# A change to a kernel

A Trainium2 kernel in Tile for eight cores. Each change is traced through the code before it is run; then its result is given, and at the end why.

## The inputs

From the reference program:

~~~python
kernel_name = 'mk_adj_resnorm_d2_adj_r2_b83687'
~~~

The reference program's inputs, by name, type and shape, before any split over the cores:

~~~text
x: bfloat16 [16, 512, 128]
adj: bfloat16 [16, 512, 512]
L0_gnn_w_se: bfloat16 [3, 128]
L0_gnn_b_se: bfloat16 [3]
L0_gnn_conv1_w: bfloat16 [128, 128, 1]
L0_gnn_bn1_g: bfloat16 [128]
L0_gnn_bn1_b: bfloat16 [128]
L0_gnn_bn1_m: bfloat16 [128]
L0_gnn_bn1_v: bfloat16 [128]
L0_gnn_conv2_w: bfloat16 [128, 128, 17]
L0_gnn_bn2_g: bfloat16 [128]
L0_gnn_bn2_b: bfloat16 [128]
L0_gnn_bn2_m: bfloat16 [128]
L0_gnn_bn2_v: bfloat16 [128]
L0_gnn_w_msg: bfloat16 [128, 128]
L0_gnn_b_msg: bfloat16 [128]
L0_gnn_w_ih: bfloat16 [384, 256]
L0_gnn_b_ih: bfloat16 [384]
L0_gnn_w_hh: bfloat16 [384, 128]
L0_gnn_b_hh: bfloat16 [384]
L1_gnn_W: bfloat16 [128, 128]
L1_gnn_bW: bfloat16 [128]
L1_gnn_wai: bfloat16 [1, 128]
L1_gnn_bai: bfloat16 [1]
L1_gnn_waj: bfloat16 [1, 128]
L1_gnn_baj: bfloat16 [1]
~~~

## The kernel

This version passes the check below.

~~~python
import concourse.tile as tile
from concourse import bass, mybir
from concourse.libnrt import ArmIdentity, fabric_of
AF = mybir.ActivationFunctionType
OP = mybir.AluOpType
ET = mybir.EngineType
BF = mybir.dt.bfloat16
I16 = mybir.dt.int16
F32 = mybir.dt.float32
F32R = mybir.dt.float32r
ALL = ("core_a", "core_b", "hbm")
NB, N, D, TAPS, PAD = 2, 512, 128, 17, 8
MASK_NEG, SINK_NEG = -9000000000000000.0, -1000000000.0
def input_shard_spec():
    return {"x": (ALL, None, None), "adj": (ALL, None, None)}
class Bank:
    def __init__(self, shape, dt, name):
        self.shape, self.dt, self.name = shape, dt, name
        self.users, self.ap, self.spare = 0, None, 0
class Step:
    def __init__(self, ways, reads, writes, bias, lag):
        self.tilt, self.hold, self.pick = 0, 0, -1
        self.ways, self.reads, self.writes, self.bias, self.lag = ways, reads, writes, bias, lag
        self.eng, self.cost, self.fn = ways[0]
        self.deps, self.succ = {}, []
        self.banks = [k for k in reads if isinstance(k, Bank)]
class Plan:
    LAT = {("PE", "PE"): 0, ("V", "V"): 127, ("A", "A"): 142, ("G", "G"): 98, ("G", "V"): 80, ("V", "G"): 190, ("V", "A"): 128,
           ("A", "V"): 152, ("A", "G"): 70, ("V", "PE"): 150, ("A", "PE"): 155}
    def __init__(self):
        self.steps, self.seen_w, self.seen_r, self.bias = [], {}, {}, 0
    def add(self, ways, reads=(), writes=(), lag=0):
        s = Step(ways, list(reads), list(writes), self.bias, lag)
        for k in s.reads:
            for w in self.seen_w.get(k, ()):
                s.deps[w] = True
        for k in s.writes:
            for r in self.seen_r.get(k, ()):
                s.deps[r] = True
            if isinstance(k, Bank):
                for w in self.seen_w.get(k, ()):
                    s.deps[w] = True
        for k in s.reads:
            self.seen_r.setdefault(k, []).append(s)
        for k in s.writes:
            if isinstance(k, Bank):
                self.seen_w[k] = [s]
                self.seen_r[k] = []
            else:
                self.seen_w.setdefault(k, []).append(s)
        for k in set(s.reads + s.writes):
            if isinstance(k, Bank):
                k.users += 1
        s.deps.pop(s, None)
        self.steps.append(s)
        return s
    def lat(self, a, b):
        return a.lag + self.LAT.get((a, b), 200 if a == "PE" else 170 if b == "PE" else 140)
    def order(self, arrivals, engine_free):
        steps = self.steps
        for s in steps:
            s.succ = []
        for s in steps:
            for d in s.deps:
                d.succ.append(s)
        for s in reversed(steps):
            s.rank = s.cost + max([s.lag + self.LAT.get((s.eng, t.eng), 150) + t.rank for t in s.succ], default=0)
        for s in steps:
            s.prio = s.rank + s.bias + s.tilt
            s.at = {}
            s.base = max([arrivals[k] for k in s.reads if k in arrivals], default=0)
            s.left = len(s.deps)
        left = {}
        for s in steps:
            for k in set(s.reads + s.writes):
                if isinstance(k, Bank):
                    left[k] = left.get(k, 0) + 1
        free_at, banks, where, ticks, reader = dict(engine_free), [0] * 8, {}, {}, {}
        todo = [s for s in steps if not s.left]
        out, end_all = [], 0
        while todo:
            best = None
            for s in todo:
                need = [k for k in s.writes if isinstance(k, Bank) and k not in where]
                t0 = 0
                if need:
                    ok = [b for b in banks if b is not None]
                    if len(ok) <= max(k.spare for k in need):
                        continue
                    t0 = min(ok)
                way = None
                for w in s.ways if s.pick < 0 else s.ways[s.pick:s.pick + 1]:
                    t = max(t0, s.base, s.at.get(w[0], 0), free_at[w[0]])
                    for k in s.banks:
                        if k in reader and reader[k][0] != w[0]:
                            t = max(t, reader[k][1] + 140)
                    if way is None or t + w[1] < way[0] + way[1][1]:
                        way = (t, w)
                key = (way[0] + s.hold, -s.prio)
                if best is None or key < best[0]:
                    best = (key, s, need, way)
            assert best, "no bank can be freed"
            _, s, need, (t, w) = best
            got = []
            for k in need:
                i = min((b, i) for i, b in enumerate(banks) if b is not None)[1]
                banks[i] = None
                where[k] = i
                got.append((k, i))
            cost = w[1]
            if w[0] == "PE":
                tick = int((t + 1906) // 3413)
                cost *= 1.0 if ticks.get(tick - 1, 0) > 1570 else 1.62
                ticks[tick] = ticks.get(tick, 0) + w[1]
            end = t + cost
            free_at[w[0]] = end
            for k in s.banks:
                if k not in reader or reader[k][1] < end:
                    reader[k] = (w[0], end)
            end_all = max(end_all, end)
            out.append((s, w, t, got))
            todo.remove(s)
            for u in s.succ:
                for x in u.ways:
                    u.at[x[0]] = max(u.at.get(x[0], 0), end + s.lag + self.LAT.get((w[0], x[0]), 200 if w[0] == "PE" else 170 if x[0] == "PE" else 140))
                u.left -= 1
                if not u.left:
                    todo.append(u)
            for k in set(s.reads + s.writes):
                if isinstance(k, Bank):
                    left[k] -= 1
                    if not left[k]:
                        banks[where[k]] = end + 190
        assert len(out) == len(steps), "unplaced steps"
        return end_all, out
    def emit(self, order, alloc):
        for s, w, t, got in order:
            for k, i in got:
                k.ap = alloc(k, i)
            w[2]()
GH = "nmpT{}"
YH = "n{}"
GATE = (0, 0)
ONE_S = (1, 1)
ADD_M = (1, 1)
HALF = (1, 1)
ON_PE = (0, 1)
BIAS_Z = (0, 1)
SPLIT_Y = (0, 0)
TILT = []
HOLD = []
PICK = []
GATHERS = [[(0, 4)], [(0, 2), (2, 4)]]
def kernel(tc, ins, outs):
    nc = tc.nc
    V, S, T, G = nc.vector, nc.scalar, nc.tensor, nc.gpsimd
    out = outs[0]
    PIECES = 3
    with tc.sbuf_pool(name="const", bufs=1) as cp, tc.psum_pool(name="banks", bufs=1) as pp:
        def const(shape, dt, name):
            return cp.tile(shape, dt, name=name)
        land = const([128, 8, NB, 512], BF, "land")
        with tc.collective(replica_groups=[list(range(8))], shared_outs=[land[:]], sems=PIECES) as cc, \
                tc.manual_schedule():
            body(tc, nc, V, S, T, G, ins, out, const, pp, land, cc)
def body(tc, nc, V, S, T, G, ins, out, const, pp, land, cc):
    idle = const([128, 512], BF, "idle")
    V.memset(idle[:], 0.0)
    ident = const([128, 128], BF, "ident")
    ones = const([128, 128], BF, "ones")
    V.memset(ones[:], 1.0)
    G.affine_select(out=ident[:], in_=ones[:], compare_op=OP.is_equal, fill=0.0, base=0,
                    pattern=[[-1, 128]], channel_multiplier=1)
    xN = const([128, NB, 4, D], BF, "xN")
    wse = const([3, D], BF, "wse")
    vB = const([4, D], BF, "vB")
    vD = const([4, D], BF, "vD")
    vC = const([9, D], BF, "vC")
    c1N = const([128, D], BF, "c1N")
    c2N = const([128, D * TAPS], BF, "c2N")
    adjN = const([128, NB, 4, N], BF, "adjN")
    wihN = const([128, 3, 2 * D], BF, "wihN")
    whhN = const([128, 3, D], BF, "whhN")
    wmN = const([128, D], BF, "wmN")
    WN = const([128, D], BF, "WN")
    bmrow = const([128, D], BF, "bmrow")
    bab = const([128, 2], BF, "bab")
    V.memset(bmrow[:], 0.0)
    V.memset(bab[:], 0.0)
    ld = nc.sync.dma_start
    bnv = ["bn1_v", "bn2_v", "bn1_g", "bn2_g", "bn1_m", "bn2_m", "bn1_b", "bn2_b"]
    def tokens(src):
        return src.rearrange("(h p k) d -> p h k d", h=2, k=2)
    def tiles(dst):
        return dst.rearrange("p (h k) d -> p h k d", h=2)
    def row(q, t, i, name):
        q(out=t[i:i + 1, :], in_=ins["L0_gnn_" + name][None, :])
    ld(out=tiles(xN[:, 0]), in_=tokens(ins["x"][0]))
    ld(out=wse[:], in_=ins["L0_gnn_w_se"][:, :])
    ld(out=tiles(xN[:, 1]), in_=tokens(ins["x"][1]))
    ld(out=tiles(adjN[:, 0]), in_=tokens(ins["adj"][0]))
    for i in range(3):
        row(ld, vB, i, bnv[i])
    row(G.dma_start, vB, 3, bnv[3])
    ld(out=c1N[:], in_=ins["L0_gnn_conv1_w"].rearrange("o i k -> o (i k)"))
    ld(out=c2N[:], in_=ins["L0_gnn_conv2_w"].rearrange("o i k -> o (i k)"))
    ld(out=wmN[:], in_=ins["L0_gnn_w_msg"][:, :])
    ld(out=bmrow[0:1], in_=ins["L0_gnn_b_msg"][None, :])
    ld(out=wihN[:], in_=ins["L0_gnn_w_ih"].rearrange("(g p) i -> p g i", p=128))
    ld(out=whhN[:], in_=ins["L0_gnn_w_hh"].rearrange("(g p) i -> p g i", p=128))
    ld(out=tiles(adjN[:, 1]), in_=tokens(ins["adj"][1]))
    ld(out=WN[:], in_=ins["L1_gnn_W"][:, :])
    for i in range(4):
        row(G.dma_start, vD, i, bnv[4 + i])
    nhalf = const([128, 4], F32, "nhalf")
    V.memset(nhalf[:], -0.5)
    warm = const([128, 4], F32, "warm")
    S.activation(warm[:], nhalf[:], AF.Exp)
    share = const([128, 128], BF, "share")
    V.memset(share[:], 1.0 / 128)
    root = const([128, 2], BF, "root")
    V.memset(root[0:64], 0.07177734375 / 64)
    V.memset(root[64:128], ((4e-5 * D) ** 0.5 - 0.07177734375) / 64)
    Wrep = const([128, 96], BF, "Wrep")
    V.memset(Wrep[:], 0.0)
    hpad = const([128, NB, 2, 266], BF, "hpad")
    V.memset(hpad[:, :, :, 0:4], 0.0)
    V.memset(hpad[:, :, :, 260:], 0.0)
    zS = [const([128, 4, 129], BF, f"zS{b}") for b in range(NB)]
    wide = [const([128, 4, N + 1], F32, f"wd{b}") for b in range(NB)]
    R = [const([96, 512], F32R, f"R{b}") for b in range(NB)]
    L = [const([96, 512], F32R, f"L{b}") for b in range(NB)]
    for b in range(NB):
        V.memset(zS[b][:, :, 128:129], 1.0)
        V.memset(wide[b][:, :, 512:513], -SINK_NEG)
        if not b:
            V.memset(R[b][32:64].bitcast(F32), -1.0)
            V.memset(L[b][0:32].bitcast(F32), -1.0)
    cen = const([128, 128], BF, "cen")
    cenm = const([128, 128], BF, "cenm")
    plan = Plan()
    def dcost(n, x=1.0):
        return 65 + n / 0.96 / x
    def acost(n, aps=0, sb=0):
        return (93 if sb else 51) + 0.833 * n + 93 * aps
    def dve(n, fn, r, w, x=1.0):
        plan.add([("V", dcost(n, x), fn)], r, w)
    def act(n, fn, r, w, aps=0, sb=0):
        plan.add([("A", acost(n, aps, sb), fn)], r, w)
    def pool(cost, fn, r, w, lag=0):
        plan.add([("G", cost, fn)], r, w, lag)
    def pe(n, fn, r, w):
        plan.add([("PE", 0.514 * n, fn)], r, w)
    def evac(n, dst, src, r, w, x=1.0):
        plan.add([("V", dcost(n, x), lambda: V.tensor_copy(dst, src())), ("A", acost(n), lambda: S.copy(dst, src()))], r, w)
    def either(n, fn, r, w, x=1.0):
        plan.add([("V", dcost(n, x), lambda: fn(V)), ("G", (2.2 if x > 1 else 2.4) * n + 30, lambda: fn(G))], r, w)
    def mm(bank, sub, lhsT, rhs, start, stop, n, r):
        pe(n, lambda: T.matmul(sub(bank.ap), lhsT=lhsT, rhs=rhs, start=start, stop=stop, skip_group_check=True),
           r, [bank])
    def load_vc():
        for k, (dst, src) in enumerate(((vC[0:3, :], ins["L0_gnn_b_ih"].rearrange("(g p) -> g p", p=128)),
                                        (vC[3:6, :], ins["L0_gnn_b_hh"].rearrange("(g p) -> g p", p=128)),
                                        (vC[6:7, :], ins["L1_gnn_wai"][:, :]), (vC[7:8, :], ins["L1_gnn_waj"][:, :]),
                                        (vC[8:9, :], ins["L1_gnn_bW"][None, :]), (bab[0:1, 0:1], ins["L1_gnn_bai"][None, :]),
                                        (bab[0:1, 1:2], ins["L1_gnn_baj"][None, :]))):
            pool(500, lambda dst=dst, src=src: G.dma_start(out=dst, in_=src), [], ["vC" if k < 5 else "bab"], 2000)
    def stay_warm():
        for k in range(4):
            p = Bank([128, 512], F32, f"warm{k}")
            p.spare = 2
            mm(p, whole, idle[:, 0:128], idle[:], True, True, 512, ["warm"])
    def warm_up():
        p = Bank([128, 512], F32, "warmps")
        for k in range(4):
            mm(p, whole, idle[:, 0:128], idle[:], True, True, 512, [])
    whole = lambda ap: ap[:]
    xT = [const([128, 512], BF, f"xT{b}") for b in range(NB)]
    msg = [const([128, 4, 128], BF, f"msg{b}") for b in range(NB)]
    wmT = const([128, 128], BF, "wmT")
    def tposes(bank, srcs, r, n=128, k=128):
        def go():
            for i, s in enumerate(srcs):
                T.transpose(bank.ap[:, i] if len(srcs) > 1 else bank.ap[:], s, ident[0:k, 0:k])
        pe(n * len(srcs), go, r, [bank])
    def x_front(b):
        p = Bank([128, 4, 128], BF, f"xTp{b}")
        tposes(p, [xN[:, b, j] for j in range(4)], [f"x{b}"])
        evac(512, xT[b][:], lambda: p.ap[:].rearrange("p j q -> p (j q)"), [p], [f"xT{b}"], 2)
    def wse_prep():
        p = Bank([128, 3], BF, "wsep")
        tposes(p, [wse[:]], ["wse"], 3, 3)
        dve(9, lambda: V.tensor_copy(Wrep[:].rearrange("c (k w) -> c k w", w=32)[:, :, 0:3],
                                     p.ap[:].unsqueeze(1).broadcast_to([128, 3, 3])), [p], ["Wrep"])
    def sim(b):
        p2 = Bank([96, 512], F32, f"SS{b}")
        if ONE_S[b]:
            p = p2
        else:
            p = Bank([64, 512], F32, f"S{b}")
            mm(p, whole, Wrep[:, 0:64], xT[b][:], True, True, 512, ["Wrep", f"xT{b}"])
        mm(p2, whole, Wrep[:], xT[b][:], True, True, 512, ["Wrep", f"xT{b}"])
        h = 0.5 ** 0.5
        act(512, lambda: S.activation(R[b][0:32], p.ap[0:32], AF.Square, scale=h), [p], [f"RL{b}"])
        act(512, lambda: S.activation(L[b][32:64], p.ap[32:64], AF.Square, scale=h), [p], [f"RL{b}"])
        evac(512, R[b][64:96], lambda: p2.ap[64:96], [p2], [f"RL{b}"])
        evac(512, L[b][64:96], lambda: p2.ap[64:96], [p2], [f"RL{b}"])
    def wm_prep():
        p = Bank([128, 128], BF, "wmp")
        tposes(p, [wmN[:]], ["wm"])
        evac(128, wmT[:], lambda: p.ap[:], [p], ["wmT"], 2)
    bmb = const([128, 128], BF, "bmb")
    def bm_prep():
        p = Bank([128, 128], F32, "bmp")
        mm(p, whole, ones[:], bmrow[:], True, True, 128, ["bm"])
        evac(128, bmb[:], lambda: p.ap[:], [p], ["bmb"])
    def message(b):
        p = Bank([128, 4, 128], F32, f"msgp{b}")
        def go():
            if not ADD_M[b]:
                T.matmul(p.ap[:], lhsT=ones[:], rhs=bmrow[:].unsqueeze(1).broadcast_to([128, 4, 128]),
                         start=True, stop=False, skip_group_check=True)
            for j in range(4):
                T.matmul(p.ap[:, j], lhsT=xT[b][:, 128 * j:128 * j + 128], rhs=wmT[:], start=(ADD_M[b] and j == 0),
                         stop=(j == 3), skip_group_check=True)
        if ADD_M[b]:
            pe(512, go, ["wmT", f"xT{b}"], [p])
            pre = const([128, 4, 128], BF, f"pre{b}")
            dve(512, lambda: V.tensor_tensor(pre[:], p.ap[:], bmb[:].unsqueeze(1).broadcast_to([128, 4, 128]), OP.add),
                [p, "bmb"], [f"pre{b}"])
            plan.add([("V", dcost(512, 4), lambda: V.tensor_scalar(msg[b][:], pre[:], 0.0, None, OP.max)),
                      ("A", acost(512, 0, 1), lambda: S.activation(msg[b][:], pre[:], AF.Relu))], [f"pre{b}"], [f"msg{b}"])
        else:
            pe(1044, go, ["bm", "wmT", f"xT{b}"], [p])
            plan.add([("A", acost(512), lambda: S.activation(msg[b][:], p.ap[:], AF.Relu)),
                      ("V", dcost(512), lambda: V.tensor_scalar(msg[b][:], p.ap[:], 0.0, None, OP.max))], [p], [f"msg{b}"])
    nmpT = [const([128, 512], BF, f"nmpT{b}") for b in range(NB)]
    def nmp(b):
        pn = Bank([128, 512], F32, f"pn{b}")
        for h in range(2):
            pa = Bank([128, 2, 4, 128], BF, f"pa{b}{h}")
            pa.spare = 3
            for i in range(2):
                def go(i=i, pa=pa, h=h):
                    for j in range(4):
                        T.transpose(pa.ap[:, i, j], adjN[:, b, j].rearrange("p (h q k) -> p h k q", h=2, k=2)[:, h, i],
                                    ident[:])
                pe(512, go, [f"adj{b}"], [pa])
            for i in range(2):
                jm = 2 * h + i
                p = Bank([128, 512], F32, f"pe{b}{jm}")
                p.spare = 1
                e = const([128, 512], BF, f"E{b}{jm}")
                a = const([128, 512], BF, f"A{b}{jm}")
                mm(p, whole, L[b][:, 128 * jm:128 * jm + 128], R[b][:], True, True, 512, [f"RL{b}"])
                act(512, lambda e=e, p=p: S.activation(e[:], p.ap[:], AF.Exp, scale=2.0), [p], [f"E{b}{jm}"])
                dve(512, lambda e=e, a=a, pa=pa, i=i: V.tensor_tensor(
                    a[:], e[:], pa.ap[:, i].rearrange("q j p -> q (j p)"), OP.mult), [f"E{b}{jm}", pa], [f"A{b}{jm}"], 2)
                mm(pn, whole, msg[b][:, jm], a[:], jm == 0, jm == 3, 512, [f"msg{b}", f"A{b}{jm}"])
        evac(512, nmpT[b][:], lambda: pn.ap[:], [pn], [f"nmpT{b}"])
    w1T = const([128, 128], BF, "w1T")
    w2T = const([128, TAPS, 128], BF, "w2T")
    sc = const([128, 2], F32, "sc")
    bi = const([128, 2], F32, "bi")
    tb = const([128, 2], F32, "tb")
    rs = const([128, 2], F32, "rs")
    rs2 = const([128, 2], F32, "rs2")
    cols = const([128, 4], F32, "cols")
    cold = const([128, 4], F32, "cold")
    dg2 = const([128, 128], BF, "dg2")
    def conv_prep():
        p = Bank([128, 4], BF, "vBp")
        tposes(p, [vB[:]], ["vB"], 4, 4)
        dve(8, lambda: V.tensor_copy(cols[:, 0:4], p.ap[:]), [p], ["cols"])
        dve(8, lambda: V.tensor_scalar(rs[:], cols[:, 0:2], 1e-5, None, OP.add), ["cols"], ["rs"])
        pool(664, lambda: G.tensor_tensor(rs2[:], rs[:], nhalf[:, 0:2], OP.pow), ["rs"], ["rs2"])
        dve(8, lambda: V.tensor_tensor(sc[:], cols[:, 2:4], rs2[:], OP.mult), ["rs2", "cols"], ["sc"])
        dve(128, lambda: V.tensor_scalar(dg2[:], ident[:], sc[:, 1:2], None, OP.mult), ["sc"], ["dg2"])
        pd = Bank([128, 4], BF, "vDp")
        tposes(pd, [vD[:]], ["vD"], 4, 4)
        dve(8, lambda: V.tensor_copy(cold[:], pd.ap[:]), [pd], ["cold"])
        dve(8, lambda: V.tensor_tensor(tb[:], cold[:, 0:2], sc[:], OP.mult), ["sc", "cold"], ["tb"])
        dve(8, lambda: V.tensor_tensor(bi[:], cold[:, 2:4], tb[:], OP.subtract), ["tb", "cold"], ["bi"])
        p1 = Bank([128, 128], BF, "w1p")
        tposes(p1, [c1N[:]], ["c1"])
        evac(128, w1T[:], lambda: p1.ap[:], [p1], ["w1T"], 2)
        c2v = c2N[:].rearrange("o (i k) -> o k i", k=TAPS)
        for k0 in range(0, TAPS, 4):
            kn = min(4, TAPS - k0)
            pw = Bank([128, 4, 128], F32, f"w2p{k0}")
            def go(p=pw, k0=k0, kn=kn):
                for k in range(kn):
                    T.matmul(p.ap[:, k], lhsT=c2v[:, k0 + k], rhs=dg2[:], start=(k == 0), stop=True,
                             skip_group_check=True)
            pe(128 * kn, go, ["c2", "dg2"], [pw])
            evac(128 * kn, w2T[:, k0:k0 + kn], lambda p=pw, kn=kn: p.ap[:, 0:kn], [pw], [f"w2T{k0 // 4}"])
        taps = w2T[:, 0:16].rearrange("i (a two) o -> i two a o", two=2)
        either(1024, lambda o: o.tensor_tensor(wsum[:], taps[:, 0], taps[:, 1], OP.add), [f"w2T{k}" for k in range(4)], ["wsum"], 2)
    xcT = [const([128, 512], BF, f"xcT{b}") for b in range(NB)]
    wsum = const([128, 8, 128], BF, "wsum")
    PARTS = [[(0, 256), (256, 512)] if HALF[b] else [(0, 512)] for b in range(NB)]
    def conv(b):
        p = Bank([128, 512], F32, f"c1{b}")
        mm(p, whole, w1T[:], xT[b][:], True, True, 512, ["w1T", f"xT{b}"])
        act(512, lambda: S.activation(hpad[:, b, :, 4:260].rearrange("c k (h p) -> c k h p", h=2),
                                      p.ap[:].rearrange("c (h k p) -> c k h p", h=2, k=2), AF.Relu,
                                      bias=bi[:, 0:1], scale=sc[:, 0:1]), [p, "bi", "sc"], [f"h{b}"], 2)
        ev, od = hpad[:, b, 0], hpad[:, b, 1]
        mix = const([128, 264], BF, f"mix{b}")
        either(264, lambda o: o.tensor_tensor(mix[:], od[:, 0:264], ev[:, 1:265], OP.add), [f"h{b}"], [f"mix{b}"], 2)
        pe_, po_ = Bank([128, 257], F32, f"ce{b}"), Bank([128, 256], F32, f"co{b}")
        for a in range(9):
            mm(pe_, whole, w2T[:, 2 * a], ev[:, a:a + 257], a == 0, a == 8, 257, [f"w2T{a // 2}", f"h{b}"])
        for a in range(8):
            mm(po_, whole, w2T[:, 2 * a + 1], od[:, a:a + 256], a == 0, a == 7, 256, [f"w2T{a // 2}", f"h{b}"])
        eS = const([128, 257], F32, f"eS{b}")
        evac(257, eS[:], lambda: pe_.ap[:], [pe_], [f"eS{b}"])
        ue, to = [const([128, 256], F32, f"{nm}{b}") for nm in ("ue", "to")]
        dve(256, lambda: V.tensor_tensor(to[:], po_.ap[:], eS[:, 1:257], OP.add), [po_, f"eS{b}"], [f"to{b}"])
        dve(256, lambda: V.tensor_tensor(ue[:], po_.ap[:], eS[:, 0:256], OP.add), [po_, f"eS{b}"], [f"ue{b}"])
        hp = lambda ap: ap.rearrange("d (h p) -> d h p", h=2)
        xk = xT[b][:].rearrange("d (h k p) -> d k h p", h=2, k=2)
        ck = xcT[b][:].rearrange("d (h k p) -> d k h p", h=2, k=2)
        ve, t2, vo = const([128, 256], BF, f"ve{b}"), const([128, 256], F32, f"t2{b}"), const([128, 256], BF, f"vo{b}")
        either(256, lambda o: o.tensor_tensor(t2[:].rearrange("d (h p) -> d h p", h=2), xk[:, 1], hp(to[:]), OP.subtract),
               [f"to{b}", f"xT{b}"], [f"t2{b}"])
        either(256, lambda o: o.tensor_tensor(hp(ve[:]), xk[:, 0], hp(ue[:]), OP.add), [f"ue{b}", f"xT{b}"], [f"ve{b}"])
        every = [f"xcT{b}{t}" for t in range(len(PARTS[b]))]
        plan.add([("V", dcost(256, 4) + 63, lambda: V.tensor_scalar(ck[:, 0], hp(ve[:]), bi[:, 1:2], 0.0, OP.add, OP.max)),
                  ("A", acost(256, 1, 1), lambda: S.activation(ck[:, 0], hp(ve[:]), AF.Relu, bias=bi[:, 1:2]))],
                 [f"ve{b}", "bi"], every)
        for t, (lo, hi) in enumerate(PARTS[b]):
            conv_part(b, t, lo // 2, hi // 2, mix, t2, vo, ck)
    def conv_part(b, t, lo, hi, mix, t2, vo, ck):
        n = hi - lo
        q = Bank([128, n], F32, f"cs{b}{t}")
        for a in range(9):
            lhsT, key = (wsum[:, a], "wsum") if a < 8 else (w2T[:, 16], "w2T4")
            mm(q, whole, lhsT, mix[:, a + lo:a + hi], a == 0, a == 8, n, [key, f"mix{b}"])
        dve(n + 64, lambda: V.scalar_tensor_tensor(vo[:, lo:hi], q.ap[:], bi[:, 1:2], t2[:, lo:hi], OP.add, OP.add),
            [q, "bi", f"t2{b}"], [f"vo{b}{t}"])
        dst = ck[:, 1, lo // 128:hi // 128]
        src = vo[:, lo:hi].rearrange("d (h p) -> d h p", p=128)
        plan.add([("V", dcost(n, 4), lambda: V.tensor_scalar(dst, src, 0.0, None, OP.max)),
                  ("A", acost(n, 0, 1), lambda: S.activation(dst, src, AF.Relu))], [f"vo{b}{t}"], [f"xcT{b}{t}"])
    wihT = const([128, 2, 3, 128], BF, "wihT")
    whhT = const([128, 3, 128], BF, "whhT")
    WT = const([128, 128], BF, "WT")
    vi8 = const([128, 1], BF, "vi8")
    vj8 = const([128, 128], BF, "vj8")
    vj2 = const([128, 128], BF, "vj2")
    C8 = const([128, 1], F32, "C8")
    bWb = const([128, 128], BF, "bWb")
    bWrep = const([128, 128], BF, "bWrep")
    Cc = const([128, 1], F32, "Cc")
    cab = const([128, 2], F32, "cab")
    brz0 = const([128, 2], F32, "brz0")
    brz = const([128, 2], F32, "brz")
    bn = const([128, 2], F32, "bn")
    cb = const([128, 9], BF, "cb")
    def gate_prep():
        for h in range(2):
            p = Bank([128, 3, 128], BF, f"wih{h}")
            tposes(p, [wihN[:, g, 128 * h:128 * h + 128] for g in range(3)], ["wih"])
            evac(384, wihT[:, h], lambda p=p: p.ap[:], [p], [f"wihT{h}"], 2)
        dve(128, lambda: V.tensor_scalar(whhN[:, 2], whhN[:, 2], 0.5, None, OP.mult), ["whh"], ["whhh"], 4)
        p2 = Bank([128, 3, 128], BF, "whhp")
        tposes(p2, [whhN[:, g] for g in range(3)], ["whh", "whhh"])
        evac(384, whhT[:], lambda: p2.ap[:], [p2], ["whhT"], 2)
        p3 = Bank([128, 9], BF, "vCp")
        tposes(p3, [vC[:]], ["vC"], 9, 9)
        dve(9, lambda: V.tensor_copy(cb[:], p3.ap[:]), [p3], ["cb"])
        dve(2, lambda: V.tensor_tensor(brz0[:], cb[:, 0:2], cb[:, 3:5], OP.add), ["cb"], ["brz0"])
        dve(2, lambda: V.tensor_scalar(brz[:], brz0[:], 0.5, None, OP.mult), ["brz0"], ["brz"])
        dve(2, lambda: V.tensor_scalar(bn[:, 1:2], cb[:, 5:6], 0.5, None, OP.mult), ["cb"], ["bn1"])
        dve(2, lambda: V.tensor_tensor(bn[:, 0:1], cb[:, 2:3], bn[:, 1:2], OP.add), ["cb", "bn1"], ["bn0"])
    def attn_prep():
        p = Bank([128, 128], F32, "WTp")
        mm(p, whole, WN[:], cen[:], True, True, 128, ["W", "cen"])
        evac(128, WT[:], lambda: p.ap[:], [p], ["WT"])
        p2 = Bank([128, 2], F32, "vvp")
        mm(p2, whole, WN[:], cb[:, 6:8], True, True, 10, ["W", "cb"])
        dve(1, lambda: V.tensor_scalar(vi8[:], p2.ap[:, 0:1], 0.8, None, OP.mult), [p2], ["vi8"])
        plan.add([("V", dcost(128), lambda: V.tensor_scalar(vj8[:], p2.ap[:, 1:2].broadcast_to([128, 128]), 0.8, None, OP.mult)),
                  ("A", acost(128), lambda: S.activation(vj8[:], p2.ap[:, 1:2].broadcast_to([128, 128]), AF.Copy, scale=0.8))],
                 [p2], ["vj8"])
        plan.add([("V", dcost(128), lambda: V.tensor_scalar(vj2[:], p2.ap[:, 1:2].broadcast_to([128, 128]), 0.2, None, OP.mult)),
                  ("A", acost(128), lambda: S.activation(vj2[:], p2.ap[:, 1:2].broadcast_to([128, 128]), AF.Copy, scale=0.2))],
                 [p2], ["vj2"])
        dve(128, lambda: V.tensor_copy(bWrep[:], cb[:, 8:9].broadcast_to([128, 128])), ["cb"], ["bWrep"])
        p3 = Bank([128, 136], F32, "bWp")
        def go():
            T.matmul(p3.ap[:, 0:128], lhsT=bWrep[:], rhs=cen[:], start=True, stop=True, skip_group_check=True)
            T.matmul(p3.ap[:, 128:130], lhsT=bWrep[:], rhs=cb[:, 6:8], start=False, stop=False, skip_group_check=True)
            T.matmul(p3.ap[:, 128:130], lhsT=ones[:], rhs=bab[:], start=False, stop=True, skip_group_check=True)
        pe(150, go, ["bWrep", "cb", "bab", "cen"], [p3])
        evac(128, bWb[:], lambda: p3.ap[:, 0:128], [p3], ["bWb"])
        dve(2, lambda: V.tensor_copy(cab[:], p3.ap[:, 128:130]), [p3], ["cab"])
        dve(1, lambda: V.tensor_tensor(Cc[:], cab[:, 0:1], cab[:, 1:2], OP.add), ["cab"], ["Cc"])
        dve(1, lambda: V.tensor_scalar(C8[:], Cc[:], 0.8, None, OP.mult), ["Cc"], ["C8"])
    x1T = [const([128, 512], BF, f"x1T{b}") for b in range(NB)]
    x1 = [const([128, 4, 128], BF, f"x1{b}") for b in range(NB)]
    SQ = float(D) ** 0.5
    def gru(b):
        tiles_ = [const([128, 512], BF, f"{nm}{b}") for nm in ("tr", "tz", "q", "zm", "w", "n", "e", "wq", "x3")]
        x3 = tiles_[-1]
        plan.add([("V", dcost(512, 4), lambda: V.tensor_scalar(x3[:], xT[b][:], 3.0, None, OP.mult)),
                  ("G", 1452, lambda: G.tensor_scalar(x3[:], xT[b][:], 3.0, None, OP.mult))], [f"xT{b}"], [f"x3{b}"])
        for t, (lo, hi) in enumerate(PARTS[b]):
            gru_part(b, t, lo, hi, *tiles_)
    def gru_part(b, u, lo, hi, tr, tz, q, zm, w, n, e, w0, x3):
        c, N_, B = slice(lo, hi), hi - lo, f"{b}{u}"
        for dst, name, g in ((tr, "r", 0), (tz, "z", 1)):
            p = Bank([128, N_], F32, f"{name}{B}")
            p.spare = 1
            mm(p, whole, wihT[:, 1, g], nmpT[b][:, c], True, False, N_, ["wihT1", f"nmpT{b}"])
            mm(p, whole, whhT[:, g], xT[b][:, c], False, False, N_, ["whhT", f"xT{b}"])
            mm(p, whole, wihT[:, 0, g], xcT[b][:, c], False, True, N_, ["wihT0", f"xcT{B}"])
            act(N_, lambda p=p, dst=dst, g=g: S.activation(dst[:, c], p.ap[:], AF.Tanh, scale=0.5, bias=brz[:, g:g + 1]),
                [p, "brz"], [f"t{name}{B}"], 1)
        pg = Bank([128, N_], F32, f"ghn{B}")
        pg.spare = 1
        mm(pg, whole, whhT[:, 2], xT[b][:, c], True, True, N_, ["whhT", f"xT{b}", GH.format(b)])
        dve(N_ + 64, lambda: V.scalar_tensor_tensor(q[:, c], pg.ap[:], bn[:, 1:2], tr[:, c], OP.add, OP.mult),
            [f"tr{B}", pg, "bn1"], [f"q{B}"])
        more = GATE[b]
        if not more:
            plan.add([("V", dcost(N_, 4), lambda: V.tensor_scalar(zm[:, c], tz[:, c], -1.0, None, OP.add)),
                      ("G", 2.9 * N_ + 20, lambda: G.tensor_scalar(zm[:, c], tz[:, c], -1.0, None, OP.add))], [f"tz{B}"], [f"zm{B}"])
            def wpool():
                G.tensor_tensor(w0[:, c], tz[:, c], xT[b][:, c], OP.mult)
                G.tensor_tensor(w[:, c], w0[:, c], x3[:, c], OP.add)
            plan.add([("V", dcost(N_ + 64), lambda: V.scalar_tensor_tensor(w[:, c], tz[:, c], 3.0, xT[b][:, c], OP.add, OP.mult)),
                      ("G", 4.4 * N_ + 100, wpool)], [f"tz{B}", f"xT{b}", f"x3{b}"], [f"wx{B}"])
            terms = [(w, f"wx{B}", cen), (e, f"e{B}", cenm)]
        else:
            plan.add([("V", dcost(N_, 2), lambda: V.tensor_tensor(w[:, c], tz[:, c], xT[b][:, c], OP.mult)),
                      ("G", 1107 * N_ / 512, lambda: G.tensor_tensor(w[:, c], tz[:, c], xT[b][:, c], OP.mult))],
                     [f"tz{B}", f"xT{b}"], [f"wx{B}"])
            zm, terms = tz, [(x3, f"x3{b}", cen), (w, f"wx{B}", cen), (n, f"n{B}", cen), (e, f"e{B}", cenm)]
        pi = Bank([128, N_], F32, f"gin{B}")
        pi.spare = 1
        mm(pi, whole, wihT[:, 1, 2], nmpT[b][:, c], True, False, N_, ["wihT1", f"nmpT{b}", GH.format(b)])
        mm(pi, whole, whhT[:, 2], xT[b][:, c], False, False, N_, ["whhT", f"xT{b}"])
        mm(pi, whole, wihT[:, 0, 2], xcT[b][:, c], False, False, N_, ["wihT0", f"xcT{B}"])
        mm(pi, whole, ident[:], q[:, c], False, True, N_, [f"q{B}"])
        act(N_, lambda: S.activation(n[:, c], pi.ap[:], AF.Tanh, bias=bn[:, 0:1]), [pi, "bn0"], [f"n{B}"], 1)
        either(N_, lambda o: o.tensor_tensor(e[:, c], zm[:, c], n[:, c], OP.mult), [f"tz{B}" if more else f"zm{B}", f"n{B}"], [f"e{B}"], 2)
        for h in range(lo // 256, hi // 256):
            K = f"{b}{h}"
            py = Bank([128, 2, 129], F32, f"y{K}")
            for k, (src, key, wt) in enumerate(terms):
                def go(src=src, wt=wt, k=k, py=py, h=h):
                    for i in range(2):
                        c0 = 256 * h + 128 * i
                        T.matmul(py.ap[:, i, 0:128], lhsT=src[:, c0:c0 + 128], rhs=wt[:], start=(i == 0 and k == 0),
                                 stop=(k == len(terms) - 1), skip_group_check=True)
                    if not k:
                        T.matmul(py.ap[:, :, 128], lhsT=ones[:], rhs=root[:], start=False, stop=True,
                                 skip_group_check=True)
                pe(256 if k else 300, go, [key, "cen", "cenm", YH.format(B)] if k < len(terms) - 1 else [key], [py])
            ss, r = [const([128, 2], F32, f"{nm}{K}") for nm in ("ss", "rb")]
            for i in range(2):
                junk = const([128, 129], BF, f"junk{K}{i}")
                act(129, lambda i=i, junk=junk, ss=ss, py=py: S.activation(junk[:], py.ap[:, i], AF.Square, scale=1 / SQ,
                                                                          accum_out=ss[:, i:i + 1]), [py], [f"ss{K}"], 1)
            pool(664, lambda r=r, ss=ss: G.tensor_tensor(r[:], ss[:], nhalf[:, 0:2], OP.pow), [f"ss{K}"], [f"rb{K}"])
            def onact(h=h, r=r, py=py):
                for i in range(2):
                    S.activation(x1[b][:, 2 * h + i], py.ap[:, i, 0:128], AF.Copy, scale=r[:, i:i + 1])
            plan.add([("V", dcost(256), lambda h=h, r=r, py=py: V.tensor_tensor(
                          x1[b][:, 2 * h:2 * h + 2], py.ap[:, :, 0:128], r[:].unsqueeze(2).broadcast_to([128, 2, 128]), OP.mult)),
                      ("A", 2 * acost(128, 1), onact)], [py, f"rb{K}"], [f"x1{K}"])
            pt = Bank([128, 2, 128], BF, f"x1Tp{K}")
            tposes(pt, [x1[b][:, 2 * h + i] for i in range(2)], [f"x1{K}"])
            evac(256, x1T[b][:, 256 * h:256 * h + 256], lambda pt=pt: pt.ap[:].rearrange("p a b -> p (a b)"), [pt],
                 [f"x1T{b}{h}"], 2)
    negm = [const([128, 4, N], BF, f"negm{b}") for b in range(NB)]
    yo = [land[:, 0, b].rearrange("p (j d) -> p j d", j=4) for b in range(NB)]
    def mask(b):
        for j in range(4):
            plan.add([("G", 1880, lambda j=j: G.tensor_scalar(negm[b][:, j], adjN[:, b, j], 0.0, MASK_NEG, OP.is_le, OP.mult)),
                      ("V", dcost(512, 4), lambda j=j: V.tensor_scalar(negm[b][:, j], adjN[:, b, j], 0.0, MASK_NEG,
                                                                       OP.is_le, OP.mult))], [f"adj{b}"], [f"ng{b}{j}"])
    def attn(b):
        vjx, vix, cx, kj, ki, kc = vj8, vi8, C8, "vj8", "vi8", "C8"
        X1T = [f"x1T{b}0", f"x1T{b}1"]
        def natural(sub, lhsT, r, start, stop):
            for h in range(2):
                mm(sub, lambda ap, h=h: ap[:, 256 * h:256 * h + 256], lhsT,
                   x1T[b][:, 256 * h:256 * h + 256].rearrange("d (k p) -> d p k", k=2), start and not h, stop, 256,
                   r + ([f"x1T{b}{h}"] if start else X1T))
        ajb = Bank([128, 512], F32, f"ajb{b}")
        natural(ajb, vjx[:], [kj], True, True)
        ajS = const([128, 512], BF, f"ajS{b}")
        evac(512, ajS[:], lambda: ajb.ap[:], [ajb], [f"ajS{b}"])
        ajL = const([128, 512], BF, f"ajL{b}")
        if not ON_PE[b]:
            plan.add([("V", dcost(512, 4), lambda: V.tensor_scalar(ajL[:], ajS[:], 0.25, None, OP.mult)),
                      ("A", acost(512, 0, 1), lambda: S.activation(ajL[:], ajS[:], AF.Copy, scale=0.25)),
                      ("G", 1452, lambda: G.tensor_scalar(ajL[:], ajS[:], 0.25, None, OP.mult))], [f"ajS{b}"], [f"ajL{b}"])
        pai = Bank([128, 4], F32, f"ai{b}")
        def go():
            for j in range(4):
                T.matmul(pai.ap[:, j:j + 1], lhsT=x1T[b][:, 128 * j:128 * j + 128], rhs=vix[:], start=(j == 0),
                         stop=(j == 3), skip_group_check=True)
        pe(200, go, [ki] + X1T, [pai])
        ai = const([128, 4], F32, f"aiS{b}")
        dve(66, lambda: V.tensor_scalar(ai[:], pai.ap[:], cx[:], None, OP.add), [pai, kc], [f"ai{b}"])
        for h in range(2):
            pz = Bank([128, 2, 128], F32, f"zz{b}{h}")
            def goz(pz=pz, h=h):
                for j in range(2):
                    c0 = 256 * h + 128 * j
                    T.matmul(pz.ap[:, j], lhsT=x1T[b][:, c0:c0 + 128], rhs=WT[:], start=(j == 0),
                             stop=(j == 1), skip_group_check=True)
                if BIAS_Z[b]:
                    T.matmul(pz.ap[:], lhsT=share[:], rhs=bWb[:].unsqueeze(1).broadcast_to([128, 2, 128]), start=False,
                             stop=True, skip_group_check=True)
            pe(512 if BIAS_Z[b] else 256, goz, ["WT", f"x1T{b}{h}"] + ["bWb"] * BIAS_Z[b], [pz])
            zd = zS[b][:, 2 * h:2 * h + 2, 0:128]
            if BIAS_Z[b]:
                evac(256, zd, lambda pz=pz: pz.ap[:], [pz], [f"zS{b}"])
            else:
                dve(256, lambda pz=pz, zd=zd: V.tensor_tensor(zd, pz.ap[:], bWb[:].unsqueeze(1).broadcast_to([128, 2, 128]), OP.add),
                    [pz, "bWb"], [f"zS{b}"])
        for h in range(2):
            K = f"{b}{h}"
            mx, den, ss, rb = [const([128, 2], F32, f"{nm}{K}") for nm in ("mx", "den", "ssb", "rrb")]
            ws, sk = wide[b][:, 2 * h:2 * h + 2], const([128, 2, 514], BF, f"pr{K}")
            for i in range(2):
                j = 2 * h + i
                rl = const([128, 512], BF, f"rl{K}{i}")
                plan.add([("V", dcost(512, 4) + 63, lambda rl=rl, j=j: V.tensor_scalar(rl[:], ajS[:], ai[:, j:j + 1], 0.0, OP.add, OP.max)),
                          ("A", acost(512, 1, 1), lambda rl=rl, j=j: S.activation(rl[:], ajS[:], AF.Relu, bias=ai[:, j:j + 1])),
                          ("G", 1961, lambda rl=rl, j=j: G.tensor_scalar(rl[:], ajS[:], ai[:, j:j + 1], 0.0, OP.add, OP.max))],
                         [f"ajS{b}", f"ai{b}"], [f"rl{K}{i}"])
                if ON_PE[b]:
                    pm = Bank([128, 512], F32, f"pm{K}{i}")
                    pm.spare = 1
                    mm(pm, whole, ident[:], negm[b][:, j], True, False, 512, [f"ng{b}{j}"] + X1T)
                    natural(pm, vj2[:], ["vj2"], False, True)
                    key, low = pm, lambda pm=pm: pm.ap[:]
                else:
                    nm = const([128, 512], BF, f"nm{K}{i}")
                    either(512, lambda o, nm=nm, j=j: o.tensor_tensor(nm[:], negm[b][:, j], ajL[:], OP.add),
                           [f"ng{b}{j}", f"ajL{b}"], [f"nm{K}{i}"], 2)
                    key, low = f"nm{K}{i}", lambda nm=nm: nm[:]
                dve(524, lambda i=i, ws=ws, mx=mx, rl=rl, low=low: V.tensor_tensor_reduce(
                    ws[:, i, 0:512], rl[:], low(), scale=-1.0, scalar=-SINK_NEG, op0=OP.add, op1=OP.min,
                    accum_out=mx[:, i:i + 1]), [f"rl{K}{i}", key], [f"mx{K}{i}", f"w{K}{i}"])
                act(512, lambda i=i, ws=ws, mx=mx, sk=sk: S.activation(sk[:, i, 0:513], ws[:, i], AF.Exp, scale=-1.0,
                                                                           bias=mx[:, i:i + 1]),
                    [f"w{K}{i}", f"mx{K}{i}"], [f"pr{K}{i}"], 1, 1)
            po = Bank([128, 2, 129], F32, f"po{K}")
            pt = Bank([128, 2, 4, 128], BF, f"pt{K}")
            y = const([128, 2, 129], F32, f"y2{K}")
            for i in range(2):
                def gop(pr=sk[:, i, 0:512], pt=pt, i=i):
                    for jm in range(4):
                        T.transpose(pt.ap[:, i, jm], pr.rearrange("p (h q k) -> p h k q", h=2, k=2)[:, jm // 2, jm % 2], ident[:])
                pe(512, gop, [f"pr{K}{i}"], [pt])
                pT = const([128, 4, 128], BF, f"pT{K}{i}")
                evac(512, pT[:], lambda pt=pt, i=i: pt.ap[:, i], [pt], [f"pT{K}{i}"], 2)
                def gov(pT=pT, po=po, i=i):
                    for jm in range(4):
                        T.matmul(po.ap[:, i], lhsT=pT[:, jm], rhs=zS[b][:, jm], start=(i == 0 and jm == 0),
                                 stop=(jm == 3), skip_group_check=True)
                pe(516, gov, [f"pT{K}{i}", f"zS{b}"], [po])
            dve(8, lambda den=den, po=po, sk=sk: V.tensor_tensor(den[:], po.ap[:, :, 128], sk[:, :, 512], OP.add),
                [po, f"pr{K}0", f"pr{K}1"], [f"den{K}"])
            dve(8, lambda den=den, y=y: V.tensor_scalar(y[:, :, 128], den[:], (1e-5 * D) ** 0.5, None, OP.mult),
                [f"den{K}"], [f"dd{K}"])
            if SPLIT_Y[b]:
                dx = const([128, 2, 128], F32, f"dx{K}")
                either(256, lambda o, dx=dx, den=den, h=h: o.tensor_tensor(
                    dx[:], x1[b][:, 2 * h:2 * h + 2], den[:].unsqueeze(2).broadcast_to([128, 2, 128]), OP.mult),
                    [f"den{K}", f"x1{K}"], [f"dx{K}"])
                dve(256, lambda y=y, dx=dx, po=po: V.tensor_tensor(y[:, :, 0:128], po.ap[:, :, 0:128], dx[:], OP.add),
                    [po, f"dx{K}"], [f"y2{K}0", f"y2{K}1"])
            for i in range(2):
                j = 2 * h + i
                if not SPLIT_Y[b]:
                    dve(190, lambda y=y, i=i, j=j, po=po, den=den: V.scalar_tensor_tensor(
                        y[:, i, 0:128], x1[b][:, j], den[:, i:i + 1], po.ap[:, i, 0:128], OP.mult, OP.add),
                        [po, f"den{K}", f"x1{K}"], [f"y2{K}{i}"])
                junk = const([128, 129], F32, f"junkb{K}{i}")
                plan.add([("A", acost(129, 1, 1), lambda y=y, i=i, ss=ss, junk=junk: S.activation(
                               junk[:], y[:, i], AF.Square, scale=1 / SQ, accum_out=ss[:, i:i + 1])),
                          ("V", dcost(137), lambda y=y, i=i, ss=ss, junk=junk: V.tensor_tensor_reduce(
                               junk[:], y[:, i], y[:, i], scale=1.0 / D, scalar=0.0, op0=OP.mult, op1=OP.add,
                               accum_out=ss[:, i:i + 1]))], [f"y2{K}{i}", f"dd{K}"], [f"ss2{K}"])
            pool(664, lambda ss=ss, rb=rb: G.tensor_tensor(rb[:], ss[:], nhalf[:, 0:2], OP.pow), [f"ss2{K}"], [f"rrb{K}"])
            def yact(y=y, rb=rb, h=h):
                for i in range(2):
                    S.activation(yo[b][:, 2 * h + i], y[:, i, 0:128], AF.Copy, scale=rb[:, i:i + 1])
            plan.add([(e, c, lambda y=y, rb=rb, h=h, o=o: o.tensor_tensor(
                yo[b][:, 2 * h:2 * h + 2], y[:, :, 0:128], rb[:].unsqueeze(2).broadcast_to([128, 2, 128]), OP.mult))
                for e, c, o in (("V", 337, V), ("G", 570, G))] + [("A", 2 * acost(128, 1, 1), yact)],
                [f"rrb{K}", f"y2{K}0", f"y2{K}1"], [f"yo{K}"])
        for n, (lo, hi) in enumerate(GATHERS[b]):
            pool(400, lambda n=n, lo=lo, hi=hi: gather(b, lo, hi, n + sum(len(g) for g in GATHERS[:b])),
                 [f"yo{b}{h}" for h in range(2) if lo <= 2 * h < hi], [f"sent{b}{n}"], 2500)
            plan.add([("Q", 728 * (hi - lo), lambda: None)], [f"sent{b}{n}"], [f"stored{b}{n}"])
    def gather(b, lo, hi, piece):
        src = yo[b][:, lo:hi].rearrange("p j d -> p (j d)")
        lnd = land[:, :, b, D * lo:D * hi]
        dst = out.rearrange("(r b) (h p k) d -> b h p r (k d)", b=NB, h=2, k=2)[b]
        fab = fabric_of("TRN2")
        everyone = [ArmIdentity(k, n=128) for k in range(128)]
        by_logical = {a.logical: a for a in everyone}
        sem = cc.sems[piece]
        for arm in tc.SwitchCoreId(engines=[ET.Pool, ET.SP], n=128):
            rank = arm.logical % 8
            base = arm.logical - rank
            r0 = by_logical[base].pa
            mask = lambda a: fab.get_dma_mask(a.pa.rid, int(a.pa.se_id), r0.rid, int(r0.se_id))
            if rank:
                cc.remote_dma(lnd[:, rank], src, remote_sem=sem, pid=r0.pnc,
                              routing_id=r0.rid, dma_engine_mask=mask(arm))
            else:
                inc = sum(bin(mask(by_logical[base + r])).count("1") for r in range(1, 8))
                cc.wait_entry_barrier(synchronizes=[])
                cc.wait_inc(sem, inc, acquire=[lnd[:, 1:]])
                for h in range(lo // 2, hi // 2):
                    nc.sync.dma_start(out=dst[h], in_=land[:, :, b, 256 * h:256 * h + 256])
    warm_up()
    plan.bias = -20000
    plan.add([("V", 541, lambda: V.memset(R[1][32:64].bitcast(F32), -1.0)),
              ("G", 600, lambda: G.memset(R[1][32:64].bitcast(F32), -1.0))], [], ["RL1"])
    plan.add([("V", 541, lambda: V.memset(L[1][0:32].bitcast(F32), -1.0)),
              ("G", 600, lambda: G.memset(L[1][0:32].bitcast(F32), -1.0))], [], ["RL1"])
    for o, src, x, op, r, w in ((cen, ident, -1.0 / 128, OP.add, [], "cen"), (cenm, cen, -1.0, OP.mult, ["cen"], "cenm")):
        plan.add([("V", 103, lambda o=o, src=src, x=x, op=op: V.tensor_scalar(o[:], src[:], x, None, op)),
                  ("G", 420, lambda o=o, src=src, x=x, op=op: G.tensor_scalar(o[:], src[:], x, None, op))], r, [w])
    plan.bias = 30000
    for b in range(NB):
        x_front(b)
    wse_prep()
    wm_prep()
    if any(ADD_M):
        bm_prep()
    conv_prep()
    load_vc()
    gate_prep()
    attn_prep()
    for b in range(NB):
        plan.bias = 30000 * (1 - b)
        sim(b)
        message(b)
        nmp(b)
        conv(b)
        gru(b)
        plan.bias = 0 * (1 - b)
        mask(b)
        attn(b)
    plan.bias = -90000
    stay_warm()
    arrivals = dict(x0=2400, wse=2400, x1=3150, adj0=4750, vB=4780, c1=4980, c2=6750, wm=6950, bm=6950, wih=7550, whh=8100, adj1=9650, W=9850, warm=2400, vD=6800, vC=9900)
    engine_free = dict(V=2050, A=1500, G=4150, PE=550, Q=0)
    for s, t, h, k in zip(plan.steps, TILT, HOLD, PICK):
        s.tilt, s.hold, s.pick = t, h, k
    plan.arrv, plan.efv = arrivals, engine_free
    best = plan.order(arrivals, engine_free)
    plan.emit(best[1], lambda k, i: pp.tile(k.shape, k.dt, name=k.name, tag=f"bank{i}"))
    return best
~~~

## The check

Each version is built for the chip and then run in the instruction-level simulator with its race detector on. The run must end, and the outputs must be finite and agree with the reference within bounds. A version can fail by a data race, a semaphore race, a deadlock, NaN or inf, wrong values, a read of memory that it has not written, or a refusal by the build. The simulator fills memory that was never written with NaN and refuses most reads of bytes that still belong to an earlier tile. Tile gives a tile its slot at its first write; tiles of one tag take their slots in the order in which the code first writes them, while other ready work may be reordered; a deadlock over slots is found when the kernel is built. The race detector takes semaphore waits and drains, with what follows from them, as order. Queue order serves between TensorE's matmuls and transposes, except in the row-tile case below; on another engine it does not order a compute instruction's write after an earlier compute instruction's read, whatever the distance. It also counts as data races, when nothing orders them, two engines on one PSUM bank and 32-partition quadrant, reads included; two matmuls from different row tiles of one tiling mode into one bank and quadrant; and two Pool instructions in which different Q7 cores both read or both write the same 16 partitions, the cores being counted from each operand's start partition. A wait on an engine's compute instruction covers its earlier compute instructions. Most reads of SBUF or PSUM bytes last written under another tensor's name are refused, padding included.

## Change 1, to the kernel above

~~~diff
--- before.py
+++ after.py
@@ -150,17 +150,17 @@
 TILT = []
 HOLD = []
 PICK = []
-GATHERS = [[(0, 4)], [(0, 2), (2, 4)]]
+GATHERS = [[(0, 2), (2, 4)], [(0, 2), (2, 4)]]
 def kernel(tc, ins, outs):
     nc = tc.nc
     V, S, T, G = nc.vector, nc.scalar, nc.tensor, nc.gpsimd
     out = outs[0]
-    PIECES = 3
+    PIECES = 4
     with tc.sbuf_pool(name="const", bufs=1) as cp, tc.psum_pool(name="banks", bufs=1) as pp:
         def const(shape, dt, name):
             return cp.tile(shape, dt, name=name)
         land = const([128, 8, NB, 512], BF, "land")
-        with tc.collective(replica_groups=[list(range(8))], shared_outs=[land[:]], sems=PIECES) as cc, \
+        with tc.collective(replica_groups=[list(range(8))], shared_outs=[land[:]], sems=2 * PIECES) as cc, \
                 tc.manual_schedule():
             body(tc, nc, V, S, T, G, ins, out, const, pp, land, cc)
 def body(tc, nc, V, S, T, G, ins, out, const, pp, land, cc):
@@ -700,8 +700,9 @@
                 [f"rrb{K}", f"y2{K}0", f"y2{K}1"], [f"yo{K}"])
         for n, (lo, hi) in enumerate(GATHERS[b]):
             pool(400, lambda n=n, lo=lo, hi=hi: gather(b, lo, hi, n + sum(len(g) for g in GATHERS[:b])),
-                 [f"yo{b}{h}" for h in range(2) if lo <= 2 * h < hi], [f"sent{b}{n}"], 2500)
-            plan.add([("Q", 728 * (hi - lo), lambda: None)], [f"sent{b}{n}"], [f"stored{b}{n}"])
+                 [f"yo{b}{h}" for h in range(2) if lo <= 2 * h < hi], [f"sent{b}{n}"], 2600)
+            plan.add([("Q", 637 * (hi - lo), lambda: None)], [f"sent{b}{n}"], [f"stored{b}{n}"])
+    sent = {}
     def gather(b, lo, hi, piece):
         src = yo[b][:, lo:hi].rearrange("p j d -> p (j d)")
         lnd = land[:, :, b, D * lo:D * hi]
@@ -716,14 +717,20 @@
             r0 = by_logical[base].pa
             mask = lambda a: fab.get_dma_mask(a.pa.rid, int(a.pa.se_id), r0.rid, int(r0.se_id))
             if rank:
-                cc.remote_dma(lnd[:, rank], src, remote_sem=sem, pid=r0.pnc,
+                cc.remote_dma(lnd[:, rank], src, remote_sem=sem, local_sem=cc.sems[4 + piece], pid=r0.pnc,
                               routing_id=r0.rid, dma_engine_mask=mask(arm))
+                sent.setdefault(arm.logical, []).append((cc.sems[4 + piece], bin(mask(arm)).count("1"), src))
+                if len(sent[arm.logical]) == 4:
+                    for done, n, read in sent[arm.logical]:
+                        cc.wait_inc(done, n, acquire_for_writing=[read], block_collective=True)
             else:
                 inc = sum(bin(mask(by_logical[base + r])).count("1") for r in range(1, 8))
+                for h in range(lo // 2, hi // 2):
+                    nc.sync.dma_start(out=dst[h][:, 0], in_=land[:, 0, b, 256 * h:256 * h + 256])
                 cc.wait_entry_barrier(synchronizes=[])
                 cc.wait_inc(sem, inc, acquire=[lnd[:, 1:]])
                 for h in range(lo // 2, hi // 2):
-                    nc.sync.dma_start(out=dst[h], in_=land[:, :, b, 256 * h:256 * h + 256])
+                    nc.sync.dma_start(out=dst[h][:, 1:], in_=land[:, 1:, b, 256 * h:256 * h + 256])
     warm_up()
     plan.bias = -20000
     plan.add([("V", 541, lambda: V.memset(R[1][32:64].bitcast(F32), -1.0)),
~~~

### Trace

1. Hunks in order.
 - `GATHERS` entry 0 changes from one piece `(0, 4)` to `(0, 2), (2, 4)`; entry 1 is unchanged.
 - `PIECES` goes from 3 to 4, and `sems=PIECES` becomes `sems=2 * PIECES`, which is 8.
 - The planning lag goes from 2500 to 2600 and the "Q" cost from 728 to 637 per tile.
 - A dictionary `sent = {}` is created once in `body`.
 - `remote_dma` gains `local_sem=cc.sems[4 + piece]`. Each sending arm records (semaphore, count, source) and at its fourth entry waits for all four.
 - The rank 0 arm stores `land[:, 0]` before the entry barrier, and the store after the wait covers `land[:, 1:]` only.
 - No SBUF tile, PSUM tile or pool tag is added.

2. Piece numbers. The index is `n + sum(len(g) for g in GATHERS[:b])`. For b=0 the sum is 0, so the pieces are 0 and 1. For b=1 the sum is 2, so the pieces are 2 and 3. Remote semaphores are `cc.sems[0..3]` and local ones `cc.sems[4..7]`. The list holds 8, so the literal 4 matches `PIECES` and no semaphore serves both purposes. Four more plus one is a small addition against the 256 on the core, of which some are reserved. Closed.

3. Readiness of each source. For b=0, n=0 the reads are `[f"yo{b}{h}" for h in range(2) if lo <= 2 * h < hi]`. With (0, 2), h=0 passes and h=1 (2 < 2) does not, so the read is `yo00`. With (2, 4), h=0 fails and h=1 passes, so the read is `yo01`. The producers write `yo[b][:, 2 * h:2 * h + 2]`, which for h=0 is columns 0 to 255 of `land[:, 0, 0]`. `src = yo[b][:, lo:hi]` is those 256 columns. Each half is sent after its own producer in emission order, and the operands name `land` itself, so Tile also sees the dependency.

4. Shapes. `dst` after `[b]` is h, p, r, (k d), so `dst[h]` is [128, 8, 256]. `dst[h][:, 0]` is [128, 256], equal to `land[:, 0, b, 256 * h:256 * h + 256]`. `dst[h][:, 1:]` is [128, 7, 256], equal to `land[:, 1:, b, ...]`. For (0, 2) the loop gives h=0 and for (2, 4) it gives h=1. Between the four pieces, rows r=0 and r=1..7, both h and both b are each written once. The two stores share no output element. Nothing is left unwritten.

5. Could the early local store read bytes not yet written? It reads `land[:, 0, b]` columns of this half, written by V, G or A in the `yo` step under the tile name `land`. That step is emitted before the gather, because the gather step depends on it through `plan.add`. Tile turns this read after write into a semaphore wait for SP. The store stands before `cc.wait_entry_barrier(synchronizes=[])`, but it needs no other core's data: remote ranks write `lnd[:, rank]` with rank at least 1. The early read and the remote writes do not overlap. The later store has `cc.wait_inc(sem, inc, acquire=[lnd[:, 1:]])` in front of it, and that region contains exactly the bytes it reads. Closed.

6. Remote counts on the receiver. `inc` sums the popcounts of the masks for ranks 1 to 7. Each sender issues one DMA per piece with `remote_sem=sem`, its own mask and that piece's semaphore. Splitting b=0 changes two things together: each half has its own semaphore, and each receives one DMA per sender. So the wait per piece still equals seven DMAs' increments. No increment of another piece can satisfy it, which is the hazard the Trainium skill's DMA page warns about when in-flight DMAs share a semaphore. Closed.

7. Sender bookkeeping by hand. Take the arm with logical 1. On the first emitted gather, `sent[1]` has length 1, no wait. After the second it has 2, after the third 3, no waits. On the fourth the length is 4, and four waits follow, one per recorded semaphore. There are four gathers, since each batch now has two pieces, so the test `len(sent[arm.logical]) == 4` is met exactly once per nonzero rank, whichever order `plan.order` gives. Logical 9 is rank 1 of the next group and has its own list. Logicals 0 and 8 never enter that branch. The dictionary belongs to `body`, so a second build starts empty.

8. Name clashes. `for done, n, read in ...` rebinds `n` inside `gather`, which does not otherwise use a variable `n`; `n=128` are keywords. The lambda's `n` belongs to `attn`. `sent` is assigned in `body` before any gather runs, because gathers run only in `plan.emit`. Closed.

9. Could the four waits hang? Each one waits on a DMA issued by the same core in this or an earlier gather. The last `remote_dma` is issued before the waits in the same arm. Those DMAs depend on the source bytes and the entry barrier only. The receiver's wait is on rank 0, and the remote DMAs do not need rank 0's stores to finish. There is no cycle.

10. Is the local count right? The recorded value is `bin(mask(arm)).count("1")`, and the remote side's already working sum uses one increment per masked engine. A local completion counted by the same engines gives the same number. The Trainium skill explains the +1 per participating engine for ordinary DMAs, but does not state the increment of `local_sem`; the builder's definition is left out. A different amount would leave a wait short and hang, so this is the residual risk. Each local semaphore has a single wait and a single DMA per core, so different increments cannot meet it.

11. `acquire_for_writing=[read]`: the recorded `src` slices are the four quarters of `land[:, 0]`, each paired with the semaphore of the DMA that read it. No later step writes them, as the `yo` steps all precede their gathers. The wait only adds order. What `block_collective=True` does is not printed; it appears to hold the collective's end until the sends are finished.

12. Planning changes. For b=0 the tail after `yo` shrinks (2600 + 1274 against 2500 + 2912), so ranks and bank choices may shift. Correctness does not rest on those: `emit` allocates `bank{i}` tiles in the order that frees them in the model, dependencies follow operands, and Tile orders reuse. The assertion `no bank can be freed` could fire only if every ready step needed a bank and too few were free for its `spare`. Nothing in the printed lines points to that.

13. Weighing. Shapes, piece indices, remote counts, output coverage and the fourth-entry test all agree. The riskiest new access is the early read of `land[:, 0]` on SP, ordered by the `yo` dependency and disjoint from every remote row. The remaining doubt is the unprinted increment of `local_sem`, which would show as a hang if it differed from the mask's popcount. The forecast is that the version passes.

Verdict before the run: it passes the check (chance of passing: 72 in 100).

### Result

The version passed the check.

## Why change 1 passed

A near version failed with a semaphore race:

~~~text
concourse.bass_interp.WorkerRaceCondition: Worker process crashed during simulation: 4 (exit code 1), 6 (exit code 1), 7 (exit code 1), 8 (exit code 1)
Worker 4 raised bass_rust.SemaphoreRace: Pool (I-4931) clears semaphore 105:collective_4_88 from 16 to 0 but is not ordered after these increments of it, which may then land after it:
Pool (I-1426) (incremented it to 16)
(The other workers' errors are in this exception's `raised`, and on stderr.)
~~~

From that version to this one:

~~~diff
--- before.py
+++ after.py
@@ -720,7 +720,7 @@
                 cc.remote_dma(lnd[:, rank], src, remote_sem=sem, local_sem=cc.sems[4 + piece], pid=r0.pnc,
                               routing_id=r0.rid, dma_engine_mask=mask(arm))
-                sent.setdefault(rank, []).append((cc.sems[4 + piece], bin(mask(arm)).count("1"), src))
-                if len(sent[rank]) == 4:
-                    for done, n, read in sent[rank]:
+                sent.setdefault(arm.logical, []).append((cc.sems[4 + piece], bin(mask(arm)).count("1"), src))
+                if len(sent[arm.logical]) == 4:
+                    for done, n, read in sent[arm.logical]:
                         cc.wait_inc(done, n, acquire_for_writing=[read], block_collective=True)
             else:
~~~

The fragile place is the new `local_sem=cc.sems[4 + piece]`: each send increments a semaphore on its own core, and that semaphore is cleared later. The rule, from the near version's message, is that a clear must be ordered after every earlier increment. `cc.wait_inc(done, n, ..., block_collective=True)` supplies this: with that argument it executes as a Pool wait, ahead of the later clear on Pool. A count that is only declared executes nothing at that place, though the end of the kernel still waits for it; where no arm declares a count on a semaphore, there is neither wait.

The wait has to run on the core that sent. `sent.setdefault(arm.logical, [])` ensures it: `GATHERS` gives four pieces, so each sending arm reaches length 4 at its own fourth gather and waits on its four semaphores.

The near version keyed by `rank`, and the switch has 128 arms with `rank = arm.logical % 8`. For rank 4, arms 4, 12, 20 and 28 filled the list within the first gather. The test held only in arm 28, for four entries with the same semaphore, and never again. Arm 4, like each of arms 1 to 7, got no wait in any gather (the message does not say which core worker 4 is). Hence I-4931 "clears semaphore 105:collective_4_88 from 16 to 0" unordered with I-1426's increment; that 105 is one of `cc.sems[4..7]` is likely, not printed. The kernel before the change passed no `local_sem`, so those increments did not exist there.

On a chip. No chip run of this version is shown, and a pass in the simulator leaves that open.

The trace in hindsight. The forecast was right. Step 7 decided it: "Logical 9 is rank 1 of the next group and has its own list" is exactly what the near version broke. The same step is false in "exactly once per nonzero rank": with 128 arms and 8 ranks it is once per nonzero-rank arm, 16 per rank and 112 in all. Steps 10 and 11 rested on left-out lines, the increment of `local_sem` and the meaning of `block_collective=True`. The pass settles the count for the simulator; step 11 guessed at the argument, which makes the wait execute on Pool. Steps 10 and 13 are also false in saying that any different amount would hang: only a smaller one leaves the wait short, while a larger one lets the wait pass before the last increments. Step 11 considered who rewrites the source and guessed at the collective's end, but the trace never asked what orders the semaphore's clear.

To carry over. When a send inside a per-core switch gains a local semaphore, check that each sending core declares or executes a wait for it before the clear, and that build-time bookkeeping is keyed by the arm and not by a rank that several arms share.
